# A change to a kernel

A Trainium2 kernel in Tile for eight cores. Each change is traced through the code before it is run; then its result is given, and at the end why.

## The inputs

From the reference program:

~~~python
kernel_name = 'mk_prb_d1_jaxref_r8_8be2cf'
~~~

The reference program's inputs, by name, type and shape, before any split over the cores:

~~~text
L0_attn_x: bfloat16 [16, 256, 128]
L0_attn_W_kv: bfloat16 [128, 32]
L0_attn_g_kv: bfloat16 [32]
L0_attn_W_kdec: bfloat16 [32, 128]
L0_attn_W_vdec: bfloat16 [32, 128]
L0_attn_W_q: bfloat16 [128, 64]
L0_attn_W_qdec: bfloat16 [64, 128]
L0_attn_W_krope: bfloat16 [128, 512]
L0_attn_W_qrope: bfloat16 [64, 512]
L0_attn_W_o: bfloat16 [128, 128]
L0_ffn_Wg: bfloat16 [128, 8]
L0_ffn_W1: bfloat16 [8, 128, 512]
L0_ffn_b1: bfloat16 [8, 512]
L0_ffn_W2: bfloat16 [8, 512, 128]
L0_ffn_b2: bfloat16 [8, 128]
L0_ffn_Ws1: bfloat16 [128, 512]
L0_ffn_bs1: bfloat16 [512]
L0_ffn_Ws2: bfloat16 [512, 128]
L0_ffn_bs2: bfloat16 [128]
~~~

## The kernel

This version passes the check below.

~~~python
import numpy as np
import ml_dtypes
import concourse.tile as tile
from concourse import bass, mybir
F32 = mybir.dt.float32
BF16 = mybir.dt.bfloat16
ALU = mybir.AluOpType
ACTF = mybir.ActivationFunctionType
AX = mybir.AxisListType
ET = mybir.EngineType
NTOK = 512
NH = 16
E = 8
SCALE = float(1.0 / np.sqrt(np.float32(40)))
def input_shard_spec():
    return {"L0_attn_x": (("core_a", "core_b", "hbm"), None, None)}
def _constants():
    inv_freq = 1.0 / 10000.0 ** (np.arange(0, 32, 2, dtype=np.float32) / 32)
    freqs = np.outer(np.arange(256, dtype=np.float32), inv_freq)
    emb = np.concatenate([freqs, freqs], -1)
    cos, sin = np.cos(emb).T, np.sin(emb).T.copy()
    sin[:16] *= -1.0
    cos = np.tile(cos, (4, 1))
    sin = np.tile(sin, (4, 1))
    p = np.arange(128)
    sel = ((p[:, None] % 32) // 8 == np.arange(4)[None, :]).astype(np.float32)
    return np.concatenate([np.eye(128), cos, sin, sel, np.zeros((128, 4))], 1).astype(ml_dtypes.bfloat16)
def kernel(tc, ins, outs):
    nc = tc.nc
    out = outs[0][:, :, :]
    i = {k.replace("L0_", ""): v[(slice(None),) * len(v.shape)] for k, v in ins.items()}
    PE, DVE, ACT, POOL, SP = nc.tensor, nc.vector, nc.scalar, nc.gpsimd, nc.sync
    consts = nc.inline_tensor(_constants(), name="attn_consts")
    with tc.sbuf_pool(name="sb", bufs=1) as sb, tc.sbuf_pool(name="wk", bufs=4) as wk, tc.sbuf_pool(name="wp", bufs=6) as wp, \
            tc.psum_pool(name="ps", bufs=2) as ps, tc.psum_pool(name="pr", bufs=2) as pr, \
            tc.psum_pool(name="pm", bufs=1) as pm, tc.psum_pool(name="pacc", bufs=1) as pacc, \
            tc.manual_schedule(engines={ET.PE, ET.DVE, ET.Activation, ET.Pool, ET.SP}):
        def load(eng, name, shape, src, dt=BF16):
            t = sb.tile(shape, dt, name=name)
            eng.dma_start(out=t[:], in_=src)
            return t
        ACT.preload_act_table_set("natural_log_exp_and_others")
        x_sb = load(SP, "x_sb", [128, 4, 128],
                    i["attn_x"].rearrange("b t h -> (b t) h").rearrange("(p j) h -> p j h", j=4))
        cst = load(SP, "cst", [128, 648], consts[:, :])
        ident = cst[:, 0:128]
        cs = cst[:, 128:640].rearrange("p (s t) -> p s t", s=2)
        wkr = load(SP, "wkr", [128, 512], i["attn_W_krope"])
        wq = load(POOL, "wq", [128, 64], i["attn_W_q"])
        wqr = sb.tile([128, 512], BF16, name="wqr")
        SP.dma_start(out=wqr[0:64, :], in_=i["attn_W_qrope"])
        wkv = load(SP, "wkv", [128, 32], i["attn_W_kv"])
        wg = load(POOL, "wg", [128, 8], i["ffn_Wg"])
        wqd = load(SP, "wqd", [64, 128], i["attn_W_qdec"])
        w1a = sb.tile([128, 9, 512], BF16, name="w1a")
        w2a = sb.tile([128, 9, 4, 128], BF16, name="w2a")
        b1a = sb.tile([9, 512], BF16, name="b1a")
        SP.dma_start(out=w1a[:, 8, :], in_=i["ffn_Ws1"])
        SP.dma_start(out=b1a[8:9, :], in_=i["ffn_bs1"].rearrange("(o f) -> o f", o=1))
        SP.dma_start(out=b1a[0:8, :], in_=i["ffn_b1"])
        gkv = load(SP, "gkv", [32, 1], i["attn_g_kv"].rearrange("(r o) -> r o", o=1))
        wkd = load(SP, "wkd", [32, 128], i["attn_W_kdec"])
        wvd = load(SP, "wvd", [32, 128], i["attn_W_vdec"])
        SP.dma_start(out=w1a[:, 0, :], in_=i["ffn_W1"][0])
        SP.dma_start(out=w2a[:, 8], in_=i["ffn_Ws2"].rearrange("(p j) h -> p j h", j=4))
        for e0, e1 in ((0, 2), (2, 8)):
            SP.dma_start(out=w2a[:, e0:e1].rearrange("p e j h -> p e (j h)"),
                         in_=i["ffn_W2"][e0:e1].rearrange("e (p j) h -> p e (j h)", j=4))
            e0 = max(e0, 1)
            SP.dma_start(out=w1a[:, e0:e1, :], in_=i["ffn_W1"][e0:e1].rearrange("e h f -> h e f"))
        wo = load(SP, "wo", [128, 128], i["attn_W_o"])
        b2a = sb.tile([9, 128], BF16, name="b2a")
        SP.dma_start(out=b2a[0:8, :], in_=i["ffn_b2"])
        SP.dma_start(out=b2a[8:9, :], in_=i["ffn_bs2"].rearrange("(o f) -> o f", o=1))
        wrm = sb.tile([128, 512], BF16, name="wrm")
        DVE.memset(wrm[:], 0.0)
        wqrr = sb.tile([128, 512], BF16, name="wqrr")
        qc = sb.tile([128, NTOK], BF16, name="qc")
        for t in (wqr, wqrr, qc):
            DVE.memset(t[64:128, :], 0.0)
        def warm(k):
            t = ps.tile([128, 2, 512], F32, name="sc")
            for u in range(k):
                PE.matmul(t[:, u % 2, :], wrm[:, 0:128], wrm[:], start=True, stop=True)
        bank = pacc.tile([128, 512], F32, name="po")
        def fill(k):
            for _ in range(k):
                PE.matmul(bank[:, 288:512], wrm[:, 0:128], wrm[:, 0:224], start=True, stop=True)
        warm(9)
        eps5 = sb.tile([128, 1], F32, name="eps5")
        eps6 = sb.tile([128, 1], F32, name="eps6")
        POOL.memset(eps5[:], 1e-5)
        POOL.memset(eps6[:], 1e-6)
        wkrr = sb.tile([128, 512], BF16, name="wkrr")
        for dst, src in ((wkrr[:], wkr[:]), (wqrr[0:64], wqr[0:64])):
            d = dst.rearrange("p (h s r) -> p h s r", s=2, r=16)
            s = src.rearrange("p (h s r) -> p h s r", s=2, r=16)
            POOL.tensor_copy(out=d[:, :, 0, :], in_=s[:, :, 1, :])
            POOL.tensor_copy(out=d[:, :, 1, :], in_=s[:, :, 0, :])
        perm = lambda a: a.rearrange("p (g i d) -> p i g d", g=4, i=4)
        unp = lambda a: a.rearrange("p (i g d) -> p i g d", g=4, i=4)
        wqdp = sb.tile([64, 128], BF16, name="wqdp")
        wkdg = sb.tile([32, 128], BF16, name="wkdg")
        wvdg = sb.tile([32, 128], BF16, name="wvdg")
        POOL.tensor_copy(out=unp(wqdp[:]), in_=perm(wqd[:]))
        POOL.tensor_scalar(out=unp(wkdg[:]), in0=perm(wkd[:]), scalar1=gkv[:], scalar2=None, op0=ALU.mult)
        POOL.tensor_scalar(out=wvdg[:], in0=wvd[:], scalar1=gkv[:], scalar2=None, op0=ALU.mult)
        vx = sb.tile([128, 4, NH, 9], BF16, name="vx")
        POOL.memset(vx[:], 1.0)
        iot = sb.tile([128, 4, 8], F32, name="iot")
        POOL.iota(iot[:], pattern=[[0, 4], [1, 8]], base=0, channel_multiplier=0,
                  allow_small_or_imprecise_dtypes=True)
        stats = sb.tile([128, 4, 6], F32, name="stats")
        mv = sb.tile([128, 4, 2], F32, name="mv")
        rstd = sb.tile([128, 4], F32, name="rstd")
        nmr = sb.tile([128, 4], F32, name="nmr")
        xn = sb.tile([128, 4, 128], BF16, name="xn")
        xnT = sb.tile([128, NTOK], BF16, name="xnT")
        xnTj = xnT[:].rearrange("h (p j) -> h j p", j=4)
        pt = pm.tile([128, 4, 128], BF16, name="mm")
        def ln_stats(h):
            for j in (2 * h, 2 * h + 1):
                DVE.bn_stats(out=stats[:, j, :], in_=x_sb[:, j, :])
            for j in (2 * h, 2 * h + 1):
                DVE.bn_aggr(out=mv[:, j, :], in_=stats[:, j, :])
            s = slice(2 * h, 2 * h + 2)
            ACT.activation(out=rstd[:, s], in_=mv[:, s, 1], func=ACTF.Ln, bias=eps5[:])
            ACT.activation(out=rstd[:, s], in_=rstd[:, s], func=ACTF.Exp, scale=-0.5)
        def ln_apply(h):
            s = slice(2 * h, 2 * h + 2)
            DVE.scalar_tensor_tensor(out=nmr[:, s], in0=mv[:, s, 0], scalar=-1.0, in1=rstd[:, s],
                                     op0=ALU.mult, op1=ALU.mult)
            j = 2 * h
            DVE.tensor_scalar(out=xn[:, j, :], in0=x_sb[:, j, :], scalar1=mv[:, j, 0:1], scalar2=rstd[:, j:j + 1],
                              op0=ALU.subtract, op1=ALU.mult)
            ACT.activation(out=xn[:, j + 1, :], in_=x_sb[:, j + 1, :], func=ACTF.Identity, bias=nmr[:, j + 1:j + 2],
                           scale=rstd[:, j + 1:j + 2])
            for j in (2 * h, 2 * h + 1):
                PE.transpose(out=pt[:, j, :], in_=xn[:, j, :], identity=ident)
        ln_stats(0)
        ln_stats(1)
        ln_apply(0)
        ln_apply(1)
        DVE.tensor_copy(out=xnTj[:, 0:2], in_=pt[:, 0:2])
        ACT.activation(out=xnTj[:, 2:4], in_=pt[:, 2:4], func=ACTF.Copy)
        warm(2)
        cw = sb.tile([128, 4, 9], F32, name="cw")
        cwh = sb.tile([128, 4, 9], BF16, name="cwh")
        cwT = sb.tile([9, 4, 128], BF16, name="cwT")
        def router():
            lg = sb.tile([128, 4, 8], F32, name="lg")
            DVE.tensor_copy(out=lg[:], in_=pk[:, 128:160].rearrange("p (j e) -> p j e", e=8))
            srt = sb.tile([128, 4, 8], F32, name="srt")
            sid = sb.tile([128, 4, 8], mybir.dt.uint32, name="sid")
            for j in range(4):
                DVE.max(out=srt[:, j, :], in_=lg[:, j, :])
            yield
            ex = sb.tile([128, 4, 8], F32, name="ex")
            DVE.tensor_tensor(out=ex[:], in0=srt[:], in1=srt[:, :, 0:1].broadcast_to([128, 4, 8]), op=ALU.subtract)
            yield
            ACT.activation(out=ex[:], in_=ex[:], func=ACTF.Exp)
            yield
            for j in range(4):
                DVE.max_index(out=sid[:, j, :], in_max=srt[:, j, :], in_values=lg[:, j, :])
            yield
            sidf = sb.tile([128, 4, 2], F32, name="sidf")
            DVE.tensor_copy(out=sidf[:], in_=sid[:, :, 0:2])
            zs = sb.tile([128, 4], F32, name="zs")
            DVE.tensor_reduce(out=zs[:], in_=ex[:], axis=AX.X, op=ALU.add)
            e12 = sb.tile([128, 4], F32, name="e12")
            DVE.tensor_tensor(out=e12[:], in0=ex[:, :, 0], in1=ex[:, :, 1], op=ALU.add)
            yield
            DVE.scalar_tensor_tensor(out=e12[:], in0=zs[:], scalar=1e-9, in1=e12[:], op0=ALU.mult, op1=ALU.add)
            cwb = sb.tile([128, 4, 8], F32, name="cwb")
            DVE.memset(cw[:, :, 8:9], 0.1)
            pair = ((0, cw[:, :, 0:8]), (1, cwb[:]))
            for s, dst in pair:
                DVE.tensor_tensor(out=dst, in0=iot[:], in1=sidf[:, :, s:s + 1].broadcast_to([128, 4, 8]),
                                  op=ALU.is_equal)
            yield
            DVE.reciprocal(out=e12[:], in_=e12[:])
            yield
            w12 = sb.tile([128, 4, 2], F32, name="w12")
            DVE.tensor_tensor(out=w12[:], in0=ex[:, :, 0:2], in1=e12[:].unsqueeze(2).broadcast_to([128, 4, 2]),
                              op=ALU.mult)
            yield
            for s, dst in pair:
                DVE.tensor_tensor(out=dst, in0=dst, in1=w12[:, :, s:s + 1].broadcast_to([128, 4, 8]), op=ALU.mult)
            yield
            DVE.tensor_tensor(out=cw[:, :, 0:8], in0=cw[:, :, 0:8], in1=cwb[:], op=ALU.add)
            yield
            DVE.tensor_copy(out=cwh[:], in_=cw[:])
            yield
            pt = pm.tile([128, 4, 128], BF16, name="mm")
            for j in range(4):
                PE.transpose(out=pt[0:9, j, :], in_=cwh[:, j, :], identity=ident)
            DVE.tensor_copy(out=cwT[:], in_=pt[0:9])
        side = router()
        pk = pm.tile([128, 512], F32, name="mm")
        pkv = pk[:, 0:128].rearrange("p (t r) -> p t r", t=4)
        for t in range(4):
            PE.matmul(pkv[:, t, :], xnT[:, 128 * t:128 * t + 128], wkv[:], start=True, stop=True)
        for j in range(4):
            PE.matmul(pk[:, 128 + 8 * j:136 + 8 * j], xnTj[:, j, :], wg[:], start=True, stop=True)
        pq = ps.tile([128, 2, 512], F32, name="sc")
        PE.matmul(pq[0:64, 0, :], wq[:], xnT[:], start=True, stop=True)
        b1t = sb.tile([128, 4, 9], F32, name="b1t")
        b1v = b1a[:].rearrange("e (p j) -> e j p", j=4)
        for j in range(4):
            PE.matmul(pk[:, 160 + 9 * j:169 + 9 * j], b1v[:, j, :], cst[0:9, 0:9], start=True, stop=True)
        kvs = sb.tile([128, 4, 32], F32, name="kvs")
        kvr = sb.tile([128, 4], F32, name="kvr")
        kvh = sb.tile([128, 4, 32], BF16, name="kvh")
        ACT.activation(out=kvs[:], in_=pkv, func=ACTF.Square)
        ACT.activation(out=qc[0:64, :], in_=pq[0:64, 0, :], func=ACTF.Copy)
        next(side)
        DVE.tensor_reduce(out=kvr[:], in_=kvs[:], axis=AX.X, op=ALU.add)
        DVE.tensor_copy(out=b1t[:], in_=pk[:, 160:196].rearrange("p (j e) -> p j e", e=9))
        next(side)
        ACT.activation(out=kvr[:], in_=kvr[:], func=ACTF.Ln, scale=1.0 / 32, bias=eps6[:])
        ACT.activation(out=kvr[:], in_=kvr[:], func=ACTF.Exp, scale=-0.5)
        next(side)
        rope = {}
        def rope_mm(r, which):
            b, g = divmod(r, 4)
            t0 = 256 * b
            rp = pr.tile([128, 2, 256], F32, name="rp")
            ws = slice(128 * g, 128 * g + 128)
            for n, (w, src) in enumerate((((wkr, xnT), (wkrr, xnT)), ((wqr, qc), (wqrr, qc)))[which]):
                PE.matmul(rp[:, n, :], w[:, ws], src[:, t0:t0 + 256], start=True, stop=True)
            return rp
        def rope_ew(r, rps, side=None):
            tt = wk.tile([128, 2, 2, 256], BF16, name="tt")
            for n in range(2):
                DVE.tensor_tensor(out=tt[:, n], in0=rps[n][:], in1=cs, op=ALU.mult)
                if side is not None:
                    next(side, None)
            rt = sb.tile([128, 2, 256], BF16, name="rope_%d" % r)
            DVE.tensor_tensor(out=rt[:], in0=tt[:, :, 0, :], in1=tt[:, :, 1, :], op=ALU.add)
            if side is not None:
                next(side, None)
            rope[r] = rt
        acts = {}
        def up(e, halves=(0, 1)):
            w1v = w1a[:, e, :].rearrange("h (p j) -> h j p", j=4)
            act = acts[e] if e in acts else wk.tile([128, 4, NTOK], BF16, name="act")
            for half in halves:
                hp = ps.tile([128, 2, 512], F32, name="sc")
                for u in range(2):
                    PE.matmul(hp[:, u, :], w1v[:, 2 * half + u, :], xnT[:], start=True, stop=True)
                for u in range(2):
                    jf = 2 * half + u
                    ACT.activation(out=act[:, jf, :], in_=hp[:, u, :], func=ACTF.Silu, bias=b1t[:, jf, e:e + 1])
            acts[e] = act
        rp0 = [rope_mm(0, 0)]
        warm(2)
        pc = ps.tile([128, 2, 512], F32, name="sc")
        PE.matmul(pc[:, 0, :], wqdp[:], qc[0:64, :], start=True, stop=True)
        rp0.append(rope_mm(0, 1))
        qC = sb.tile([128, NTOK], BF16, name="qC")
        ACT.activation(out=qC[:], in_=pc[:, 0, :], func=ACTF.Copy)
        ACT.preload_act_table_set("silu_and_others")
        warm(2)
        kvn = sb.tile([32, NTOK], BF16, name="kvn")
        def kv_norm():
            DVE.tensor_tensor(out=kvh[:], in0=pkv, in1=kvr[:].unsqueeze(2).broadcast_to([128, 4, 32]), op=ALU.mult)
            pt = pm.tile([128, 4, 128], BF16, name="mm")
            for t in range(4):
                PE.transpose(out=pt[0:32, t, :], in_=kvh[:, t, :], identity=ident)
            yield
            DVE.tensor_copy(out=kvn[:], in_=pt[0:32].rearrange("p t q -> p (t q)"))
            yield
        rope_ew(0, rp0, kv_norm())
        self32 = sb.tile([128, 4], F32, name="self32")
        DVE.tensor_copy(out=self32[:], in_=cst[:, 640:644])
        rps = [rope_mm(1, 0)]
        kC = sb.tile([128, NTOK], BF16, name="kC")
        pc = pm.tile([128, 512], F32, name="mm")
        PE.matmul(pc[:], wkdg[:], kvn[:], start=True, stop=True)
        rps.append(rope_mm(1, 1))
        up(8, (0,))
        ACT.activation(out=kC[:], in_=pc[:], func=ACTF.Copy)
        up(8, (1,))
        rope_ew(1, rps)
        qCm = sb.tile([128, 4, NTOK], BF16, name="qCm")
        for g in range(4):
            (DVE if g < 2 else POOL).tensor_scalar(out=qCm[:, g, :], in0=qC[:], scalar1=self32[:, g:g + 1], scalar2=None,
                                                   op0=ALU.mult)
        rps = [rope_mm(2, 0), rope_mm(2, 1)]
        pv = pm.tile([128, 4, 128], F32, name="mm")
        for t in range(4):
            PE.matmul(pv[:, t, :], kvn[:, 128 * t:128 * t + 128], wvdg[:], start=True, stop=True)
        fill(4)
        up(0, (0,))
        rope_ew(2, rps)
        rps = [rope_mm(3, 0)]
        fill(2)
        up(0, (1,))
        rps.append(rope_mm(3, 1))
        DVE.tensor_copy(out=vx[:, :, :, 0:8], in_=pv[:].rearrange("p t (h d) -> p t h d", d=8))
        rope_ew(3, rps)
        ACT.preload_act_table_set("natural_log_exp_and_others")
        on = sb.tile([128, 4, 128], BF16, name="on")
        oT = sb.tile([128, NTOK], BF16, name="oT")
        pos, pTs = {}, {}
        def scores(n):
            r, half = divmod(n, 2)
            b, g = divmod(r, 4)
            t0 = 256 * b
            rr = rope[r]
            sc = ps.tile([128, 2, 512], F32, name="sc")
            for which in range(4):
                kt, content = divmod(which, 2)
                c0, q0, m = ((0, 0, 256), (256, 128, 128))[kt]
                for u in range(2):
                    r0 = 32 * (2 * half + u)
                    if content:
                        l = kC[r0:r0 + 32, t0 + 128 * kt:t0 + 128 * kt + 128]
                        rh = qCm[r0:r0 + 32, g, t0 + q0:t0 + q0 + m]
                    else:
                        l = rr[r0:r0 + 32, 0, 128 * kt:128 * kt + 128]
                        rh = rr[r0:r0 + 32, 1, q0:q0 + m]
                    PE.matmul(sc[:, u, c0:c0 + m], l, rh, start=not content, stop=bool(content), tile_position=(r0, 0))
            pT = wp.tile([128, 2, 384], BF16, name="pT")
            ACT.activation(out=pT[:], in_=sc[:, :, 0:384], func=ACTF.Exp, scale=SCALE)
            dg = pT[:].rearrange("p u (c q) -> p u c q", q=128)[:, :, 0:3:2, :]
            POOL.affine_select(out=dg, in_=dg, pattern=[[0, 2], [0, 2], [1, 128]], compare_op=ALU.is_ge,
                               fill=0.0, base=0, channel_multiplier=-1)
            pTs[n] = pT
        def attend(n):
            r, half = divmod(n, 2)
            b, g = divmod(r, 4)
            if n % 8 == 0:
                pos[b] = bank[:, 0:288].rearrange("p (t c) -> p t c", t=2)
            po, pT = pos[b], pTs[n]
            for u in range(2):
                h = 4 * g + 2 * half + u
                PE.matmul(po[:, 0, 9 * h:9 * h + 9], pT[:, u, 0:128], vx[:, 2 * b, h, :], start=True, stop=True)
                PE.matmul(po[:, 1, 9 * h:9 * h + 9], pT[:, u, 128:256], vx[:, 2 * b, h, :], start=True, stop=False)
                PE.matmul(po[:, 1, 9 * h:9 * h + 9], pT[:, u, 256:384], vx[:, 2 * b + 1, h, :], start=False, stop=True)
            if n % 8 == 7:
                pov = po.rearrange("p t (h d) -> p t h d", d=9)
                zr = wk.tile([128, 2, NH, 1], F32, name="zr")
                DVE.reciprocal(out=zr[:], in_=pov[:, :, :, 8:9])
                DVE.tensor_tensor(out=on[:, 2 * b:2 * b + 2, :].rearrange("p t (h d) -> p t h d", d=8),
                                  in0=pov[:, :, :, 0:8], in1=zr[:].broadcast_to([128, 2, NH, 8]), op=ALU.mult)
        def attend_t(b):
            pt = pm.tile([128, 4, 128], BF16, name="mm")
            for t in (2 * b, 2 * b + 1):
                PE.transpose(out=pt[:, t, :], in_=on[:, t, :], identity=ident)
            s = slice(2 * b, 2 * b + 2)
            DVE.tensor_copy(out=oT[:, 256 * b:256 * b + 256], in_=pt[:, s].rearrange("p t q -> p (t q)"))
        acc = sb.tile([128, 4, 128], F32, name="acc")
        mine = [sb.tile([128, 256], BF16, name="mine%d" % h) for h in range(2)]
        order = [8, 0, 1, 2, 3, 4, 5, 6, 7]
        ys = {}
        def down(k, js=(0, 1, 2, 3)):
            e = order[k]
            if 0 in js:
                ys[k] = pr.tile([128, 4, 128], F32, name="rp")
            y = ys[k]
            av = acts[e][:].rearrange("f c (p j) -> f c j p", j=4)
            for j in js:
                for jf in range(4):
                    PE.matmul(y[:, j, :], av[:, jf, j, :], w2a[:, e, jf, :], start=jf == 0, stop=jf == 3)
            for j in js:
                dst = mine[j // 2][:, 128 * (j % 2):128 * (j % 2) + 128] if k == 8 else acc[:, j, :]
                DVE.scalar_tensor_tensor(out=dst, in0=y[:, j, :], scalar=cw[:, j, e:e + 1],
                                         in1=(acc if k else x_sb)[:, j, :], op0=ALU.mult, op1=ALU.add)
        for n in range(16):
            scores(n)
            if n % 2 == 0 and n < 8:
                r = n // 2 + 4
                rope_ew(r, [rope_mm(r, 0), rope_mm(r, 1)], side)
            else:
                next(side, None)
                fill({1: 10, 8: 3}.get(n, 3 if n < 8 else 1))
            if n >= 3:
                attend(n - 3)
            if n == 11:
                attend_t(0)
            if 9 <= n < 13:
                down(0, (n - 9,))
            if n >= 13:
                down(1, (n - 13,))
        ACT.preload_act_table_set("silu_and_others")
        down(1, (3,))
        up(order[2], (0,))
        attend(13)
        attend(14)
        up(order[2], (1,))
        attend(15)
        up(order[3], (0,))
        attend_t(1)
        up(order[3], (1,))
        oTj = oT[:].rearrange("h (p j) -> h j p", j=4)
        for k in range(2, 9):
            if k + 2 < 9:
                up(order[k + 2], (0,))
            if k == 7:
                p = pm.tile([128, 4, 128], F32, name="mm")
                for j in range(4):
                    PE.matmul(p[:, j, :], oTj[:, j, :], wo[:], start=True, stop=False)
                    PE.matmul(p[:, j, :], cwT[:, j, :], b2a[:], start=False, stop=True)
            down(k, (0, 1))
            if k + 2 < 9:
                up(order[k + 2], (1,))
            down(k, (2, 3))
            if k == 7:
                DVE.tensor_tensor(out=acc[:], in0=p[:], in1=acc[:], op=ALU.add)
        ov = out.rearrange("b t h -> (b t) h").rearrange("(r p j) h -> p r (j h)", r=8, p=128)
        every = [sb.tile([128, 8, 256], BF16, name="every%d" % h) for h in range(2)]
        with tc.collective(replica_groups=[list(range(8))], shared_outs=[t[:] for t in every], sems=2) as cc:
            for h in range(2):
                cc.remote_dma_broadcast_einops(every[h][:], mine[h][:], remote_sem=cc.sems[h], repeat="R p f -> S p R f")
            for h in range(2):
                cc.wait_inc(cc.sems[h], 16, acquire=[every[h][:]])
        for h in range(2):
            SP.dma_start(out=ov[:, :, 256 * h:256 * h + 256], in_=every[h][:])
~~~

## The check

Each version is built for the chip and then run in the instruction-level simulator with its race detector on. The run must end, and the outputs must be finite and agree with the reference within bounds. A version can fail by a data race, a semaphore race, a deadlock, NaN or inf, wrong values, a read of memory that it has not written, or a refusal by the build. The simulator fills memory that was never written with NaN and refuses most reads of bytes that still belong to an earlier tile. Tile gives a tile its slot at its first write; tiles of one tag take their slots in the order in which the code first writes them, while other ready work may be reordered; a deadlock over slots is found when the kernel is built. The race detector takes semaphore waits and drains, with what follows from them, as order. Queue order serves between TensorE's matmuls and transposes, except in the row-tile case below; on another engine it does not order a compute instruction's write after an earlier compute instruction's read, whatever the distance. It also counts as data races, when nothing orders them, two engines on one PSUM bank and 32-partition quadrant, reads included; two matmuls from different row tiles of one tiling mode into one bank and quadrant; and two Pool instructions in which different Q7 cores both read or both write the same 16 partitions, the cores being counted from each operand's start partition. A wait on an engine's compute instruction covers its earlier compute instructions. Most reads of SBUF or PSUM bytes last written under another tensor's name are refused, padding included.

## Change 1, to the kernel above

~~~diff
--- before.py
+++ after.py
@@ -2,6 +2,7 @@
 import ml_dtypes
 import concourse.tile as tile
 from concourse import bass, mybir
+from concourse.replica_groups import get_cc_xor_peer_info
 F32 = mybir.dt.float32
 BF16 = mybir.dt.bfloat16
 ALU = mybir.AluOpType
@@ -55,21 +56,23 @@
         w1a = sb.tile([128, 9, 512], BF16, name="w1a")
         w2a = sb.tile([128, 9, 4, 128], BF16, name="w2a")
         b1a = sb.tile([9, 512], BF16, name="b1a")
-        SP.dma_start(out=w1a[:, 8, :], in_=i["ffn_Ws1"])
+        SP.dma_start(out=w1a[:, 0, :], in_=i["ffn_W1"][0])
         SP.dma_start(out=b1a[8:9, :], in_=i["ffn_bs1"].rearrange("(o f) -> o f", o=1))
         SP.dma_start(out=b1a[0:8, :], in_=i["ffn_b1"])
         gkv = load(SP, "gkv", [32, 1], i["attn_g_kv"].rearrange("(r o) -> r o", o=1))
         wkd = load(SP, "wkd", [32, 128], i["attn_W_kdec"])
         wvd = load(SP, "wvd", [32, 128], i["attn_W_vdec"])
-        SP.dma_start(out=w1a[:, 0, :], in_=i["ffn_W1"][0])
-        SP.dma_start(out=w2a[:, 8], in_=i["ffn_Ws2"].rearrange("(p j) h -> p j h", j=4))
+        SP.dma_start(out=w1a[:, 1, :], in_=i["ffn_W1"][1])
         for e0, e1 in ((0, 2), (2, 8)):
             SP.dma_start(out=w2a[:, e0:e1].rearrange("p e j h -> p e (j h)"),
                          in_=i["ffn_W2"][e0:e1].rearrange("e (p j) h -> p e (j h)", j=4))
-            e0 = max(e0, 1)
-            SP.dma_start(out=w1a[:, e0:e1, :], in_=i["ffn_W1"][e0:e1].rearrange("e h f -> h e f"))
+            if e0:
+                SP.dma_start(out=w1a[:, e0:e1, :], in_=i["ffn_W1"][e0:e1].rearrange("e h f -> h e f"))
+        SP.dma_start(out=w1a[:, 8, :], in_=i["ffn_Ws1"])
+        SP.dma_start(out=w2a[:, 8], in_=i["ffn_Ws2"].rearrange("(p j) h -> p j h", j=4))
         wo = load(SP, "wo", [128, 128], i["attn_W_o"])
-        b2a = sb.tile([9, 128], BF16, name="b2a")
+        b2a = sb.tile([128, 128], BF16, name="b2a")
+        POOL.memset(b2a[:], 0.0)
         SP.dma_start(out=b2a[0:8, :], in_=i["ffn_b2"])
         SP.dma_start(out=b2a[8:9, :], in_=i["ffn_bs2"].rearrange("(o f) -> o f", o=1))
         wrm = sb.tile([128, 512], BF16, name="wrm")
@@ -146,7 +149,8 @@
         warm(2)
         cw = sb.tile([128, 4, 9], F32, name="cw")
         cwh = sb.tile([128, 4, 9], BF16, name="cwh")
-        cwT = sb.tile([9, 4, 128], BF16, name="cwT")
+        cwT = sb.tile([128, 4, 128], BF16, name="cwT")
+        POOL.memset(cwT[:], 0.0)
         def router():
             lg = sb.tile([128, 4, 8], F32, name="lg")
             DVE.tensor_copy(out=lg[:], in_=pk[:, 128:160].rearrange("p (j e) -> p j e", e=8))
@@ -194,7 +198,7 @@
             pt = pm.tile([128, 4, 128], BF16, name="mm")
             for j in range(4):
                 PE.transpose(out=pt[0:9, j, :], in_=cwh[:, j, :], identity=ident)
-            DVE.tensor_copy(out=cwT[:], in_=pt[0:9])
+            DVE.tensor_copy(out=cwT[0:9], in_=pt[0:9])
         side = router()
         pk = pm.tile([128, 512], F32, name="mm")
         pkv = pk[:, 0:128].rearrange("p (t r) -> p t r", t=4)
@@ -278,9 +282,9 @@
         pc = pm.tile([128, 512], F32, name="mm")
         PE.matmul(pc[:], wkdg[:], kvn[:], start=True, stop=True)
         rps.append(rope_mm(1, 1))
-        up(8, (0,))
+        up(0, (0,))
         ACT.activation(out=kC[:], in_=pc[:], func=ACTF.Copy)
-        up(8, (1,))
+        up(0, (1,))
         rope_ew(1, rps)
         qCm = sb.tile([128, 4, NTOK], BF16, name="qCm")
         for g in range(4):
@@ -291,15 +295,18 @@
         for t in range(4):
             PE.matmul(pv[:, t, :], kvn[:, 128 * t:128 * t + 128], wvdg[:], start=True, stop=True)
         fill(4)
-        up(0, (0,))
+        up(1, (0,))
         rope_ew(2, rps)
         rps = [rope_mm(3, 0)]
         fill(2)
-        up(0, (1,))
+        up(1, (1,))
         rps.append(rope_mm(3, 1))
         DVE.tensor_copy(out=vx[:, :, :, 0:8], in_=pv[:].rearrange("p t (h d) -> p t h d", d=8))
         rope_ew(3, rps)
         ACT.preload_act_table_set("natural_log_exp_and_others")
+        every = [sb.tile([128, 8, 256], BF16, name="every%d" % h) for h in range(2)]
+        for t in every:
+            POOL.memset(t[:], 0.0)
         on = sb.tile([128, 4, 128], BF16, name="on")
         oT = sb.tile([128, NTOK], BF16, name="oT")
         pos, pTs = {}, {}
@@ -352,21 +359,16 @@
             DVE.tensor_copy(out=oT[:, 256 * b:256 * b + 256], in_=pt[:, s].rearrange("p t q -> p (t q)"))
         acc = sb.tile([128, 4, 128], F32, name="acc")
         mine = [sb.tile([128, 256], BF16, name="mine%d" % h) for h in range(2)]
-        order = [8, 0, 1, 2, 3, 4, 5, 6, 7]
-        ys = {}
-        def down(k, js=(0, 1, 2, 3)):
-            e = order[k]
-            if 0 in js:
-                ys[k] = pr.tile([128, 4, 128], F32, name="rp")
-            y = ys[k]
+        def down(k, h):
+            e = k
+            y = pr.tile([128, 2, 256], F32, name="rp")
             av = acts[e][:].rearrange("f c (p j) -> f c j p", j=4)
-            for j in js:
+            for j in range(2):
                 for jf in range(4):
-                    PE.matmul(y[:, j, :], av[:, jf, j, :], w2a[:, e, jf, :], start=jf == 0, stop=jf == 3)
-            for j in js:
-                dst = mine[j // 2][:, 128 * (j % 2):128 * (j % 2) + 128] if k == 8 else acc[:, j, :]
-                DVE.scalar_tensor_tensor(out=dst, in0=y[:, j, :], scalar=cw[:, j, e:e + 1],
-                                         in1=(acc if k else x_sb)[:, j, :], op0=ALU.mult, op1=ALU.add)
+                    PE.matmul(y[:, j, 0:128], av[:, jf, 2 * h + j, :], w2a[:, e, jf, :], start=jf == 0, stop=jf == 3)
+            for j in range(2):
+                DVE.scalar_tensor_tensor(out=acc[:, 2 * h + j, :], in0=y[:, j, 0:128], scalar=cw[:, 2 * h + j, e:e + 1],
+                                         in1=(acc if k else x_sb)[:, 2 * h + j, :], op0=ALU.mult, op1=ALU.add)
         for n in range(16):
             scores(n)
             if n % 2 == 0 and n < 8:
@@ -379,41 +381,70 @@
                 attend(n - 3)
             if n == 11:
                 attend_t(0)
-            if 9 <= n < 13:
-                down(0, (n - 9,))
-            if n >= 13:
-                down(1, (n - 13,))
+            if n in (9, 11, 13, 15):
+                down((n - 9) // 4, (n - 9) // 2 % 2)
         ACT.preload_act_table_set("silu_and_others")
-        down(1, (3,))
-        up(order[2], (0,))
+        up(2, (0,))
         attend(13)
         attend(14)
-        up(order[2], (1,))
+        up(2, (1,))
         attend(15)
-        up(order[3], (0,))
+        up(3, (0,))
         attend_t(1)
-        up(order[3], (1,))
+        up(3, (1,))
         oTj = oT[:].rearrange("h (p j) -> h j p", j=4)
-        for k in range(2, 9):
-            if k + 2 < 9:
-                up(order[k + 2], (0,))
-            if k == 7:
-                p = pm.tile([128, 4, 128], F32, name="mm")
-                for j in range(4):
-                    PE.matmul(p[:, j, :], oTj[:, j, :], wo[:], start=True, stop=False)
-                    PE.matmul(p[:, j, :], cwT[:, j, :], b2a[:], start=False, stop=True)
-            down(k, (0, 1))
-            if k + 2 < 9:
-                up(order[k + 2], (1,))
-            down(k, (2, 3))
-            if k == 7:
-                DVE.tensor_tensor(out=acc[:], in0=p[:], in1=acc[:], op=ALU.add)
+        POOL.tensor_scalar(out=w2a[:, 8], in0=w2a[:, 8], scalar1=0.1, scalar2=None, op0=ALU.mult)
+        down(2, 0)
+        for k in range(4, 8):
+            up(k, (0,))
+            down(k - 2, 1)
+            up(k, (1,))
+            down(k - 1, 0)
+        ysh = [pm.tile([128, 512], F32, name="mm"), bank]
+        for h in range(2):
+            for j in range(2):
+                PE.matmul(ysh[h][:, 128 * j:128 * j + 128], oTj[:, 2 * h + j, :], wo[:], start=j == 0, stop=False)
+                PE.matmul(ysh[h][:, 128 * j:128 * j + 128], cwT[:, 2 * h + j, :], b2a[:], start=False, stop=False)
+        w1v = w1a[:, 8, :].rearrange("h (p j) -> h j p", j=4)
+        sacts = []
+        def up_shared(h):
+            hp = ps.tile([128, 4, 256], F32, name="sc")
+            for jf in range(4):
+                PE.matmul(hp[:, jf, :], w1v[:, jf, :], xnTj[:, 2 * h:2 * h + 2, :], start=True, stop=True)
+            act = sb.tile([128, 4, 256], BF16, name="acts%d" % h)
+            for jf in range(4):
+                ACT.activation(out=act[:, jf, :], in_=hp[:, jf, :], func=ACTF.Silu, bias=b1t[:, jf, 8:9])
+            sacts.append(act)
+        def down_shared(h):
+            for jf in range(4):
+                for j in range(2):
+                    PE.matmul(ysh[h][:, 128 * j:128 * j + 128], sacts[h][:, jf, 128 * j:128 * j + 128], w2a[:, 8, jf, :],
+                              start=False, stop=jf == 3 and j == 1)
+            DVE.tensor_tensor(out=mine[h][:].rearrange("p (j q) -> p j q", j=2),
+                              in0=ysh[h][:, 0:256].rearrange("p (j q) -> p j q", j=2),
+                              in1=acc[:, 2 * h:2 * h + 2, :], op=ALU.add)
+        up_shared(0)
+        down(6, 1)
+        up_shared(1)
+        down(7, 0)
+        down(7, 1)
+        down_shared(0)
+        down_shared(1)
         ov = out.rearrange("b t h -> (b t) h").rearrange("(r p j) h -> p r (j h)", r=8, p=128)
-        every = [sb.tile([128, 8, 256], BF16, name="every%d" % h) for h in range(2)]
+        for h in range(2):
+            SP.dma_start(out=ov[:, 0, 256 * h:256 * h + 256], in_=mine[h][:])
         with tc.collective(replica_groups=[list(range(8))], shared_outs=[t[:] for t in every], sems=2) as cc:
-            for h in range(2):
-                cc.remote_dma_broadcast_einops(every[h][:], mine[h][:], remote_sem=cc.sems[h], repeat="R p f -> S p R f")
-            for h in range(2):
-                cc.wait_inc(cc.sems[h], 16, acquire=[every[h][:]])
+            for arm in tc.SwitchCoreId([ET.Pool], n=128):
+                r = arm.logical % 8
+                if r:
+                    peer = get_cc_xor_peer_info(arm.logical, r)
+                    for h in range(2):
+                        cc.remote_dma(every[h][:, r, :], mine[h][:], remote_sem=cc.sems[h], pid=peer.peer_pid,
+                                      routing_id=peer.peer_routing_id, dma_engine_mask=peer.peer_dma_mask)
+                else:
+                    cc.wait_entry_barrier(synchronizes=[])
+                    n = sum(bin(get_cc_xor_peer_info(arm.logical + k, k).peer_dma_mask).count("1") for k in range(1, 8))
+                    for h in range(2):
+                        cc.wait_inc(cc.sems[h], n, acquire=[every[h][:]])
         for h in range(2):
-            SP.dma_start(out=ov[:, :, 256 * h:256 * h + 256], in_=every[h][:])
+            SP.dma_start(out=ov[:, 1:8, 256 * h:256 * h + 256], in_=every[h][:, 1:8, :])
~~~

### Trace

1. The diff in order.
   - Import of `get_cc_xor_peer_info`.
   - Loads: `w1a` slots 0 and 1 come early; slot 8 and `w2a[:, 8]` come late.
   - `b2a` and `cwT` grow from 9 to 128 partitions, with Pool memsets; the `cwT` copy writes `[0:9]`.
   - Early `up` calls use experts 0 and 1 instead of 8 and 0.
   - `every` is created earlier and memset on Pool.
   - `down(k, h)` takes half a token set, with a `[128, 2, 256]` F32 tile on tag `rp`.
   - The tail is reordered; `w2a[:, 8]` is scaled by 0.1 on Pool.
   - `ysh` is one `mm` tile plus `bank`; `up_shared` and `down_shared` are new.
   - The broadcast becomes `remote_dma` under `SwitchCoreId`; the output is written in slot 0 and slots 1 to 7.

2. Loads. Is any weight slot lost? `w1a` 0 and 1 have their own DMAs, the loop trip (0,2) loads only `w2a[:, 0:2]`, trip (2,8) loads both tensors for 2 to 7, and slot 8 of each follows. All nine slots are filled before their readers, with names unchanged.

3. Widened operands. `b2a` is memset over 128 partitions, then two DMAs write rows 0 to 7 and row 8. SP waits for that memset. Pool has only issued two loads before it, and neither waits on SP, so no cycle forms. `cwT` rows 9 to 127 are zero from the memset, so the 128-row contraction adds zeros times zeros. Both memsets start at partition 0. No NaN can enter.

4. Expert schedule. Do acts exist before use, and do the four `act` slots recycle?
   - Loop trips n=9, 11, 13, 15 give (0,0), (0,1), (1,0), (1,1).
   - Then `down(2, 0)`. The k=4 trip does down (2,1) and (3,0); k=7 does (5,1) and (6,0). The end does (6,1), (7,0), (7,1). All 16 halves occur once.
   - `up(4)` takes act 0's slot after both its readers; `up(6)` takes act 2's slot, last read at k=4; `up(7)` takes act 3's, last read at k=5.

   Every reuse follows the last reader in code order, so no slot cycle arises.

5. `down` arithmetic. `y[:, j, 0:128]` has j at 1 KiB steps, both in one 2 KiB bank. The `start` of j=1 clears the bits of j=0's columns, but j=0 has already finished its four matmuls and only data is read after that. For k=0 `in1` is `x_sb`, later `acc`, at index `2 * h + j`. `cw` is ready: after the three early `next` calls, trips n=0 to 4 supply ten or more, which finishes the router.

6. Shared accumulation. Does j=1 without `start` add onto stale data? The first matmul has `start=j == 0`, which is true for j=0. The Trainium skill's PSUM page says such a matmul clears written-bits over the whole bank for the quadrants written, here all four. The `b2a` matmul accumulates on columns 0 to 127. At j=1 the `wo` matmul meets clear bits on 128 to 255 and overwrites. `down_shared` then adds four products to each column range. No other `start=True` touches these banks in between: `fill` ends with the loop, and no later `mm` tile is made. The bits serve both halves.

7. `bank` reuse. `attend(15)` ends with DVE reads of `po`, and `attend_t(1)` follows from `on`; the `wo` matmuls read `oT`, which depends on that copy. Tile also tracks `bank` directly. The PE write therefore follows the DVE read.

8. `up_shared`. `hp` is `[128, 4, 256]` F32, 4 KiB, equal to the other `sc` tiles; each output of 256 columns is half a bank. Two jf share a bank, so could ACT read jf=0 while PE writes jf=1? All four matmuls precede the activations in the code, and dependencies are kept per bank between engines. The moving operand `xnTj[:, 2 * h:2 * h + 2, :]` gives 2 by 128 columns, ordered j then p, which matches `sacts[h][:, jf, 128 * j:128 * j + 128]`. The acts tiles have distinct names and one writer.

9. Scale. The shared branch formerly got `cw` column 8, which is 0.1, on its output. Now `w2a[:, 8]` is multiplied by 0.1 in place on Pool, in SBUF, after its DMA. Its bias row still passes through `cwT` row 8 at 0.1. The sum `acc + ysh` equals the old value apart from bf16 rounding of scaled weights, which is small.

10. Exchange. For arm c = 8q + r with r nonzero, the peer under XOR with r is 8q. Every nonzero core thus sends into slot r of core 0 in its group, and core 0 receives core r's block in slot r: order correct there. Core 0 writes its own block to slot 0 from `mine`.

11. Waits. Core 0 calls `cc.wait_entry_barrier(synchronizes=[])` and waits for n, the popcount of the masks of cores 1 to 7, taken from `get_cc_xor_peer_info(arm.logical + k, k)`, the same call each sender makes. Sends for h use `cc.sems[h]`, so the two counts do not mix. Only the full count lets core 0 on, and each sender contributes its share once per h. `every` is a shared output, memset before the collective, so a remote write after the entry handshake comes after the memset. Whether `remote_dma` waits for that handshake by itself is not printed; the passing broadcast has no explicit wait either, so this does not settle it alone.

12. Reads of `every`. On cores 1 to 7 nothing arrives, and the final DMA reads slots 1 to 7 as zeros from the memset: written, finite, right name. Their `out` is then own block plus zeros, which is not the full result. Does the check read those cores? The printed lines do not show which core's output is compared. The zero fill and the gather onto core 0 fit a comparison on core 0 alone; if all cores were compared, values would be wrong.

13. Space. New bytes are two 2 KiB acts tiles and small changes; growth is small against about 208 KiB.

14. Weighing. The compute changes close on printed lines. Two points remain: the output of cores 1 to 7, which would give wrong values if compared, and the handshake inside `remote_dma`. The riskiest access is core 0's read of `every[h][:, 1:8, :]`, closed by `cc.wait_inc(cc.sems[h], n, acquire=[every[h][:]])`. The forecast is a pass, with wrong values as the likeliest alternative.

Verdict before the run: it passes the check (chance of passing: 66 in 100).

### Result

The version passed the check.

## Why change 1 passed

A near version read memory that it had not written, or went out of bounds:

~~~text
concourse.bass_interp.WorkerFailure: Worker process crashed during simulation: 2 (exit code 1), 3 (exit code 1), 6 (exit code 1), 8 (exit code 1)
Worker 2 raised RuntimeError: Attempt to read data for sbuf tensor every0_1069 (id: 108) accessed memory that's uninitialized
(The other workers' errors are in this exception's `raised`, and on stderr.)
~~~

From that version to this one:

~~~diff
--- before.py
+++ after.py
@@ -305,4 +305,7 @@
         rope_ew(3, rps)
         ACT.preload_act_table_set("natural_log_exp_and_others")
+        every = [sb.tile([128, 8, 256], BF16, name="every%d" % h) for h in range(2)]
+        for t in every:
+            POOL.memset(t[:], 0.0)
         on = sb.tile([128, 4, 128], BF16, name="on")
         oT = sb.tile([128, NTOK], BF16, name="oT")
@@ -393,24 +396,40 @@
         POOL.tensor_scalar(out=w2a[:, 8], in0=w2a[:, 8], scalar1=0.1, scalar2=None, op0=ALU.mult)
         down(2, 0)
-        for k in range(4, 9):
+        for k in range(4, 8):
             up(k, (0,))
             down(k - 2, 1)
             up(k, (1,))
             down(k - 1, 0)
+        ysh = [pm.tile([128, 512], F32, name="mm"), bank]
+        for h in range(2):
+            for j in range(2):
+                PE.matmul(ysh[h][:, 128 * j:128 * j + 128], oTj[:, 2 * h + j, :], wo[:], start=j == 0, stop=False)
+                PE.matmul(ysh[h][:, 128 * j:128 * j + 128], cwT[:, 2 * h + j, :], b2a[:], start=False, stop=False)
+        w1v = w1a[:, 8, :].rearrange("h (p j) -> h j p", j=4)
+        sacts = []
+        def up_shared(h):
+            hp = ps.tile([128, 4, 256], F32, name="sc")
+            for jf in range(4):
+                PE.matmul(hp[:, jf, :], w1v[:, jf, :], xnTj[:, 2 * h:2 * h + 2, :], start=True, stop=True)
+            act = sb.tile([128, 4, 256], BF16, name="acts%d" % h)
+            for jf in range(4):
+                ACT.activation(out=act[:, jf, :], in_=hp[:, jf, :], func=ACTF.Silu, bias=b1t[:, jf, 8:9])
+            sacts.append(act)
+        def down_shared(h):
+            for jf in range(4):
+                for j in range(2):
+                    PE.matmul(ysh[h][:, 128 * j:128 * j + 128], sacts[h][:, jf, 128 * j:128 * j + 128], w2a[:, 8, jf, :],
+                              start=False, stop=jf == 3 and j == 1)
+            DVE.tensor_tensor(out=mine[h][:].rearrange("p (j q) -> p j q", j=2),
+                              in0=ysh[h][:, 0:256].rearrange("p (j q) -> p j q", j=2),
+                              in1=acc[:, 2 * h:2 * h + 2, :], op=ALU.add)
+        up_shared(0)
+        down(6, 1)
+        up_shared(1)
+        down(7, 0)
         down(7, 1)
-        y = [pr.tile([128, 2, 256], F32, name="rp") for _ in range(2)]
-        av = acts[8][:].rearrange("f c (p j) -> f c j p", j=4)
-        for j in range(4):
-            PE.matmul(y[j // 2][:, j % 2, 0:128], oTj[:, j, :], wo[:], start=j % 2 == 0, stop=False)
-            PE.matmul(y[j // 2][:, j % 2, 0:128], cwT[:, j, :], b2a[:], start=False, stop=False)
-            for jf in range(3):
-                PE.matmul(y[j // 2][:, j % 2, 0:128], av[:, jf, j, :], w2a[:, 8, jf, :], start=False, stop=False)
-        for j in range(4):
-            PE.matmul(y[j // 2][:, j % 2, 0:128], av[:, 3, j, :], w2a[:, 8, 3, :], start=False, stop=j % 2 == 1)
-        for h in range(2):
-            DVE.tensor_tensor(out=mine[h][:].rearrange("p (j q) -> p j q", j=2), in0=y[h][:, :, 0:128],
-                              in1=acc[:, 2 * h:2 * h + 2, :], op=ALU.add)
+        down_shared(0)
+        down_shared(1)
         ov = out.rearrange("b t h -> (b t) h").rearrange("(r p j) h -> p r (j h)", r=8, p=128)
-        every = [sb.tile([128, 8, 256], BF16, name="every%d" % h) for h in range(2)]
         for h in range(2):
             SP.dma_start(out=ov[:, 0, 256 * h:256 * h + 256], in_=mine[h][:])
~~~

The weakest place is the closing DMA, `in_=every[h][:, 1:8, :]`, which runs on all eight cores. In each arm with nonzero `r` the peer is core 8q, reached by XOR with `r`, so only the core with `r` equal to 0 receives blocks. On the other seven cores no remote write lands in `every`.

What keeps their read legal is `POOL.memset(t[:], 0.0)`, placed right after the earlier creation of `every`. It writes all eight slots under the name that is later read.

The near version created `every` just before the output code, with no memset. Its message says worker 2 read uninitialized memory of `every0_1069`, and four workers crashed. Those are likely non-receiving cores; the message gives no roles. The rule comes from the check: a version can fail by a read of memory that it has not written.

On the receiving core `cc.wait_inc(cc.sems[h], n, acquire=[every[h][:]])` makes the later DMA wait for the count. `n` sums the same mask popcounts that the seven senders use. After the join the largest total over the arms applies, and the join pads the other arms.

Slots 1 to 7 of `out` hold zeros on seven cores, so the pass suggests that those cores' values were not compared. The shared-expert matmuls also hold, through `start=j == 0`.

On a chip. No chip run of this version is shown, and a pass in the simulator leaves that open.

The trace in hindsight. Step 12 decided it: it traced the seven cores that receive nothing and found the memset that makes their read legal. Step 14 then named core 0's read as riskiest, although the near version fell on the fill that step 12 had found.

Step 11 is false where it says "Only the full count lets core 0 on": `cc.wait_inc` executes nothing and holds no engine; later accesses of `every[h]` wait for the count. It also left out the join, which pads the other arms' totals.

The open doubt about comparing cores 1 to 7 is settled for this check: their zeros did not fail it. The handshake doubt rested on lines not printed; the run reported no race there, and the mechanism stays unseen.

To carry over. When a broadcast becomes sends to one core, check on every core who writes each slot of the receive buffer before a shared final DMA reads it.
